# A change to a kernel

A Trainium2 kernel in Tile for eight cores. Each change is traced through the code before it is run; then its result is given, and at the end why.

## The inputs

From the reference program:

~~~python
kernel_name = 'mk_conv_preact_d1_conv_nchw128_846b3b'
_drawn_inputs = setup_float32
def setup_float32(seed: int = 0):
    np.random.seed(seed)
    _w = jnp.asarray
    def _rec_inputs():
        import jax
        import jax.numpy as jnp
        _gk = jax.random.key(0)
        x = -0.0001142 + 0.9999 * jax.random.normal(jax.random.fold_in(_gk, 1), (64, 128, 36, 100), jnp.float32)
        return x
    x = _rec_inputs()
    def _L0_conv_setup():
        import jax, jax.numpy as jnp
        import numpy as np
        B, C, H, W = (64, 128, 36, 100)
        KSZ = 9
        PAD = 4
        key = jax.random.key(0)
        k1, k2 = jax.random.split(key, 2)
        x = jax.random.normal(k1, (B, C, H, W), dtype=jnp.float32)
        kernel = jax.random.normal(k2, (C, KSZ, 1, C), dtype=jnp.float32) * 0.02
        bias = jnp.zeros((C,), dtype=jnp.float32)
        return {'x': x, 'kernel': kernel, 'bias': bias}
    _L0_conv_all = _L0_conv_setup()
    _L0_conv_in = {k: v for k, v in _L0_conv_all.items() if k in ('kernel', 'bias', )}
    del _L0_conv_all
    return {
        "x": x,
        "L0_conv_kernel": _L0_conv_in["kernel"],
        "L0_conv_bias": _L0_conv_in["bias"],
    }
def setup_float32(seed=0):
    import zlib
    import numpy as np
    out = dict(_drawn_inputs(seed))
    spreads = {'L0_conv_bias': (0.0, 0.1)}
    factors = {}
    for name, (base, spread) in spreads.items():
        noise = np.random.default_rng([zlib.crc32(name.encode()), seed]).standard_normal(out[name].shape)
        drawn = base * np.exp(spread * noise) if base else spread * noise
        out[name] = jnp.asarray(drawn.astype(out[name].dtype))
    for name, factor in factors.items():
        out[name] = (out[name] * factor).astype(out[name].dtype)
    return out
def setup_inputs():
    return {k: jnp.asarray(v).astype(jnp.bfloat16) for k, v in setup_float32(0).items()}
~~~

## The kernel

This version passes the check below.

~~~python
import numpy as np
import concourse.bass as bass
from concourse import mybir
from concourse.libnrt import (
    PhysicalAddress,
    get_dma_mask_from_physical,
    logical_to_physical_core_id,
)
DT = mybir.dt.bfloat16
F32 = mybir.dt.float32
ACT = mybir.ActivationFunctionType
ALU = mybir.AluOpType
ENG = mybir.EngineType
B, C, H, W = 64, 128, 36, 100
KS, PAD = 9, 4
NB = 8
WP = W + 2 * PAD
N = H * W
ROUNDS0 = [(0, 3), (3, 6), (6, 12), (12, 18), (18, 27), (27, 36)]
ROUNDS = [(0, 9), (9, 18), (18, 27), (27, 36)]
NLAND = 3
NA = 22 * W
def input_shard_spec():
    return {}
def _routes(arm):
    rank = arm.logical % 8
    base = arm.logical - rank
    phys = [logical_to_physical_core_id(base + r, arm.node_id_4, trn_type="TRN2") for r in range(8)]
    masks = [get_dma_mask_from_physical(p, phys[0]) for p in phys]
    return rank, PhysicalAddress.from_phys(phys[0]), masks
def kernel(tc, ins, outs):
    nc = tc.nc
    x, ker, bias = ins["x"], ins["L0_conv_kernel"], ins["L0_conv_bias"]
    out = outs[0]
    groups = [list(range(8))]
    with (
        tc.sbuf_pool(name="const", bufs=1) as cp,
        tc.sbuf_pool(name="xs", bufs=1) as xp,
        tc.sbuf_pool(name="os", bufs=8) as op,
        tc.sbuf_pool(name="small", bufs=2) as sp,
        tc.psum_pool(name="ps", bufs=3) as pp,
        tc.psum_pool(name="pst", bufs=1) as pstp,
        tc.manual_schedule(engines={ENG.PE, ENG.DVE, ENG.Activation, ENG.SP, ENG.Pool}),
    ):
        pid = nc.sync.partition_id()
        on0 = pid == 0
        wt = cp.tile([C, KS, C], DT, name="wt")
        gt = cp.tile([C, C], F32, name="gt")
        bb = cp.tile([C, 1], DT, name="bb")
        bf = cp.tile([C, 1], F32, name="bf")
        nb = cp.tile([C, 1], F32, name="nb")
        eps = cp.tile([C, 1], F32, name="eps")
        dum = cp.tile([C, 1], F32, name="dum")
        junk = cp.tile([C, N - NA], DT, name="junk")
        zz = cp.tile([C, 512], DT, name="zz")
        xs = [xp.tile([C, N], DT, name=f"x{b}") for b in range(NB)]
        xn = [[xp.tile([C, H, WP], DT, name=f"xn{q}{g}") for g in range(2)] for q in range(2)]
        land = [[xp.tile([C, 2, 900], DT, name=f"ld{s}{r}") for r in range(1, 8)] for s in range(NLAND)]
        stage = [nc.dram_tensor(f"fwd{i}", [C, N], DT) for i in range(2)]
        def load(b, r0, r1, **kw):
            nc.sync.dma_start(
                out=xs[b][:, r0 * W:r1 * W],
                in_=x[bass.ds(pid * NB + b, 1), :, r0:r1, :].rearrange("b c h w -> c (b h w)"), **kw)
        for b in range(2):
            for r0, r1 in ((22, 36), (0, 11), (11, 22)):
                load(b, r0, r1)
            if b == 0:
                nc.scalar.dma_start(out=bb[:], in_=bias[:].rearrange("(c o) -> c o", o=1))
        nc.sync.dma_start(out=wt[:], in_=ker[:, :, 0, :])
        for b in range(2, 4):
            load(b, 0, H)
        fwd = (pid >> 1) == 1
        for i in range(2):
            nc.sync.dma_start(out=stage[i][:, :], in_=x[bass.ds(pid * 2 + i, 1)].rearrange("b c h w -> (b c) (h w)"),
                              cond=fwd, cond_hint=True)
        nc.vector.memset(eps[:], 1e-5)
        nc.vector.memset(zz[:], 0.0)
        nc.scalar.activation(dum[:], eps[:], ACT.Sqrt)
        nc.gpsimd.memset(gt[:], 0.125)
        g3 = gt[:].rearrange("c (a b) -> c a b", b=4)
        nc.gpsimd.affine_select(g3, g3, [[-4, 32], [0, 4]], ALU.is_ge, 0.0, base=0, channel_multiplier=1)
        nc.gpsimd.affine_select(g3, g3, [[4, 32], [0, 4]], ALU.is_ge, 0.0, base=3, channel_multiplier=-1)
        for q in range(2):
            for g in range(2):
                nc.gpsimd.memset(xn[q][g][:, :, 0:PAD], 0.0)
                nc.gpsimd.memset(xn[q][g][:, :, PAD + W:WP], 0.0)
        def warm(n):
            wp = pstp.tile([C, 512], F32, name="warm")
            for _ in range(n):
                nc.tensor.matmul(wp[:], zz[:, 0:C], zz[:], start=True, stop=True)
        class Norm:
            def __init__(self, b, q, g, split):
                self.b, self.q, self.g, self.split = b, q, g, split
                self.nbn = 5 if split else 16
                f = self.nbn
                self.bnt = sp.tile([C, f, 6], F32, name="bn", tag=f"bn{g}{f}")
                self.mom = sp.tile([C, 2], F32, name="mom", tag=f"mom{g}")
                self.acc = sp.tile([C, 2], F32, name="acc", tag=f"acc{g}")
                self.gs = sp.tile([C, 2], F32, name="gs", tag=f"gs{g}")
                for k in ("nv", "sd", "rs", "nm", "nmb"):
                    setattr(self, k, sp.tile([C, 1], F32, name=k, tag=f"{k}{g}"))
            def sums(self):
                nc.scalar.activation(junk[:], xs[self.b][:, NA:], ACT.Copy, scale=2.0 / N, accum_out=self.acc[:, 0:1])
            def squares(self):
                nc.scalar.activation(junk[:], xs[self.b][:, NA:], ACT.Square, scale=float((2.0 / N) ** 0.5), accum_out=self.acc[:, 1:2])
            def bn(self, i):
                n = (NA if self.split else N) // self.nbn
                nc.vector.bn_stats(self.bnt[:, i, :], xs[self.b][:, i * n:(i + 1) * n])
            def aggr(self):
                m = self.mom
                nc.vector.bn_aggr(m[:], self.bnt[:].rearrange("c a b -> c (a b)"))
                nc.vector.scalar_tensor_tensor(m[:, 1:2], m[:, 0:1], m[:, 0:1], m[:, 1:2], ALU.mult, ALU.add)
                if self.split:
                    nc.vector.scalar_tensor_tensor(m[:], m[:], 2.0 * NA / N, self.acc[:], ALU.mult, ALU.add)
                else:
                    nc.vector.tensor_scalar_mul(m[:], m[:], 2.0)
                self.ps = pstp.tile([C, 2], F32, name="pst")
                nc.tensor.matmul(self.ps[:], gt[:], m[:], start=True, stop=True)
            def var(self):
                ps = self.ps
                nc.vector.tensor_copy(self.gs[:], ps[:])
                nc.vector.tensor_scalar(self.nv[:], ps[:, 0:1], ps[:, 0:1], ps[:, 1:2], ALU.mult, ALU.subtract)
                nc.vector.tensor_scalar_min(self.nv[:], self.nv[:], 0.0)
                nc.scalar.activation(self.sd[:], self.nv[:], ACT.Sqrt, bias=eps[:, 0:1], scale=-1.0)
            def scale(self):
                nc.vector.reciprocal(self.rs[:], self.sd[:])
                self.ap(0, 1, "v")
                nc.vector.scalar_tensor_tensor(self.nm[:], self.gs[:, 0:1], -1.0, self.rs[:], ALU.mult, ALU.mult)
                nc.vector.tensor_add(self.nmb[:], self.nm[:], bf[:])
            def ap(self, r0, r1, eng):
                o = xn[self.q][self.g][:, r0:r1, PAD:PAD + W]
                i = xs[self.b][:].rearrange("c (h w) -> c h w", w=W)[:, r0:r1, :]
                if r0 == 0:
                    nc.vector.tensor_scalar(o, i, self.gs[:, 0:1], self.rs[:, 0:1], ALU.subtract, ALU.mult)
                elif eng == "s":
                    nc.scalar.activation(o, i, ACT.Identity, bias=self.nmb[:, 0:1], scale=self.rs[:, 0:1])
                else:
                    e = nc.vector if eng == "v" else nc.gpsimd
                    e.tensor_scalar(o, i, self.rs[:, 0:1], self.nmb[:, 0:1], ALU.mult, ALU.add)
            def steps(self):
                s = [lambda i=i: self.bn(i) for i in range(self.nbn)]
                s += [self.aggr, self.var, self.scale]
                s += [lambda a=a: self.ap(a, a + 7, "s") for a in range(1, H, 7)]
                return s
        nround = [0]
        def send_round(p, r0, r1, o):
            k = nround[0]
            nround[0] += 1
            n = (r1 - r0) * W
            ld = land[k % NLAND]
            nc.sync.dma_start(
                out=out[2 * p:2 * p + 2, :, r0:r1, :].rearrange("b c h w -> c b (h w)"),
                in_=o[:], cond=on0, cond_hint=True,
            )
            lds = [t[:].rearrange("c b f -> c (b f)")[:, 0:2 * n] for t in ld]
            with tc.collective(replica_groups=groups, shared_outs=[t[:] for t in ld], sems=7,
                               stream=k % NLAND, alternate_barrier_sems=True) as cc:
                for arm in tc.SwitchCoreId([ENG.Pool], n=128):
                    rank, pa, masks = _routes(arm)
                    if rank == 0:
                        cc.wait_entry_barrier(synchronizes=[])
                        for r in range(1, 8):
                            cc.wait_inc(cc.sems[r - 1], bin(masks[r]).count("1"), acquire=[ld[r - 1][:]])
                    else:
                        cc.remote_dma(
                            lds[rank - 1], o[:].rearrange("c b f -> c (b f)"),
                            remote_sem=cc.sems[rank - 1], pid=pa.pnc, routing_id=arm.pa.rid,
                            dma_engine_mask=masks[rank],
                        )
            for r in range(1, 8):
                b0 = r * NB + 2 * p
                nc.sync.dma_start(
                    out=out[b0:b0 + 2, :, r0:r1, :].rearrange("b c h w -> c b (h w)"),
                    in_=lds[r - 1].rearrange("c (b f) -> c b f", b=2), cond=on0, cond_hint=True,
                )
            if k == 2:
                for b in range(4, NB):
                    load(b, 0, H, cond=pid > 0, cond_hint=True)
        n0, n1 = (Norm(g, 0, g, True) for g in range(2))
        n0.sums()
        n0.squares()
        for i in range(5):
            n0.bn(i)
        warm(26)
        n0.aggr()
        n1.sums()
        n1.bn(0)
        n0.var()
        n1.bn(1)
        nc.vector.tensor_copy(bf[:], bb[:])
        nc.vector.tensor_scalar_mul(nb[:], bf[:], -1.0)
        n0.scale()
        n1.squares()
        n0.ap(1, 8, "v")
        n0.ap(8, 22, "s")
        n0.ap(22, 36, "p")
        warm(8)
        for i in range(2, 5):
            n1.bn(i)
        def second():
            n1.aggr()
            n1.var()
            n1.scale()
            n1.ap(1, 8, "v")
            n1.ap(8, 22, "s")
            n1.ap(22, 36, "p")
        with tc.collective(replica_groups=groups, shared_outs=[xs[b][:] for b in range(4, NB)], sems=4,
                           stream="x") as cc:
            for arm in tc.SwitchCoreId([ENG.Pool], n=128):
                rank, pa, masks = _routes(arm)
                if rank in (2, 3):
                    for i in range(2):
                        b = 2 * rank + i
                        cc.remote_dma(xs[b][:], stage[i][:, :], remote_sem=cc.sems[b - 4], pid=pa.pnc,
                                      routing_id=arm.pa.rid, dma_engine_mask=masks[rank])
                else:
                    cc.wait_entry_barrier(synchronizes=[])
                if rank == 0:
                    for b in range(4, NB):
                        cc.wait_inc(cc.sems[b - 4], bin(masks[b // 2]).count("1"), acquire=[xs[b][:]])
        fillers = []
        for p in range(NB // 2):
            q = p % 2
            rounds = ROUNDS0 if p == 0 else ROUNDS
            prep = []
            if p + 1 < NB // 2:
                for g in range(2):
                    prep += Norm(2 * p + 2 + g, 1 - q, g, False).steps()
            nprep = len(prep)
            ri, cur, done = 0, None, 0
            for h in range(H):
                r0, r1 = rounds[ri]
                if h == r0:
                    cur = op.tile([C, 2, (r1 - r0) * W], DT, name="o")
                for g in range(2):
                    if p == 0 and h == 0 and g == 1:
                        second()
                    pt = pp.tile([C, W], F32, name=f"pt{g}")
                    for t in range(KS):
                        nc.tensor.matmul(pt[:], wt[:, t, :], xn[q][g][:, h, t:t + W], start=(t == 0), stop=(t == KS - 1))
                    if h + 1 < H:
                        a = xn[q][g][:, h + 1, PAD:PAD + W]
                        nc.vector.scalar_tensor_tensor(a, pt[:], nb[:, 0:1], a, ALU.max, ALU.add)
                    nc.scalar.activation(cur[:, g, (h - r0) * W:(h - r0 + 1) * W], pt[:], ACT.Relu, bias=bf[:, 0:1])
                    while fillers:
                        fillers.pop(0)()
                if (h - r0) % 3 == 2:
                    a0, a1 = h - 2, h + 1
                    def add(cur=cur, p=p, r0=r0, a0=a0, a1=a1):
                        e = nc.vector if p == 0 else nc.gpsimd
                        for g in range(2):
                            oo = cur[:, g, (a0 - r0) * W:(a1 - r0) * W]
                            e.tensor_add(oo, oo, xs[2 * p + g][:, a0 * W:a1 * W])
                    fillers.append(add)
                    if a1 == r1:
                        fillers.append(lambda p=p, r0=r0, r1=r1, cur=cur: send_round(p, r0, r1, cur))
                        ri += 1
                lead = 3 if p == 0 else 0
                want = nprep * max(0, h + 1 - lead) // (H - 2 - lead)
                while done < min(want, nprep):
                    prep[done]()
                    done += 1
        while fillers:
            fillers.pop(0)()
~~~

## The check

Each version is built for the chip and then run in the instruction-level simulator with its race detector on. The run must end, and the outputs must be finite and agree with the reference within bounds. A version can fail by a data race, a semaphore race, a deadlock, NaN or inf, wrong values, a read of memory that it has not written, or a refusal by the build. The simulator fills memory that was never written with NaN and refuses most reads of bytes that still belong to an earlier tile. Tile gives a tile its slot at its first write; tiles of one tag take their slots in the order in which the code first writes them, while other ready work may be reordered; a deadlock over slots is found when the kernel is built.

## Change 1, to the kernel above

~~~diff
--- before.py
+++ after.py
@@ -14,12 +14,21 @@
 B, C, H, W = 64, 128, 36, 100
 KS, PAD = 9, 4
 NB = 8
+NJ = NB // 2
 WP = W + 2 * PAD
 N = H * W
-ROUNDS0 = [(0, 3), (3, 6), (6, 12), (12, 18), (18, 27), (27, 36)]
-ROUNDS = [(0, 9), (9, 18), (18, 27), (27, 36)]
-NLAND = 3
-NA = 22 * W
+FWD0 = 3
+LAG = 5
+CUTS = [2, 5, 8, 11, 14, 18, 22, 27, 31, 36]
+for _j in range(1, 4):
+    CUTS += [36 * _j + d for d in (5, 10, 15, 20, 25, 31, 36)]
+CUTS += [149]
+MAXR = 12
+BNL = 200
+NLAND = 4
+BN = 460
+ACT_COLS = [[(0, 650), (1110, 1760)], [(0, 900), (900, 1760)]]
+DVE_COLS = [[650, 1760, 2220, 2680, 3140], [1760, 2220, 2680, 3140]]
 def input_shard_spec():
     return {}
 def _routes(arm):
@@ -28,6 +37,8 @@
     phys = [logical_to_physical_core_id(base + r, arm.node_id_4, trn_type="TRN2") for r in range(8)]
     masks = [get_dma_mask_from_physical(p, phys[0]) for p in phys]
     return rank, PhysicalAddress.from_phys(phys[0]), masks
+def _arrivals(masks, ranks):
+    return sum(bin(masks[r]).count("1") for r in ranks)
 def kernel(tc, ins, outs):
     nc = tc.nc
     x, ker, bias = ins["x"], ins["L0_conv_kernel"], ins["L0_conv_bias"]
@@ -46,40 +57,49 @@
         on0 = pid == 0
         wt = cp.tile([C, KS, C], DT, name="wt")
         gt = cp.tile([C, C], F32, name="gt")
+        gta = [cp.tile([C, C], F32, name=f"gta{g}") for g in range(2)]
         bb = cp.tile([C, 1], DT, name="bb")
         bf = cp.tile([C, 1], F32, name="bf")
         nb = cp.tile([C, 1], F32, name="nb")
-        eps = cp.tile([C, 1], F32, name="eps")
         dum = cp.tile([C, 1], F32, name="dum")
-        junk = cp.tile([C, N - NA], DT, name="junk")
+        acc = cp.tile([C, 4, 3], F32, name="acc")
+        junk = cp.tile([C, 1760], DT, name="junk")
         zz = cp.tile([C, 512], DT, name="zz")
         xs = [xp.tile([C, N], DT, name=f"x{b}") for b in range(NB)]
         xn = [[xp.tile([C, H, WP], DT, name=f"xn{q}{g}") for g in range(2)] for q in range(2)]
-        land = [[xp.tile([C, 2, 900], DT, name=f"ld{s}{r}") for r in range(1, 8)] for s in range(NLAND)]
-        stage = [nc.dram_tensor(f"fwd{i}", [C, N], DT) for i in range(2)]
-        def load(b, r0, r1, **kw):
+        land = [[xp.tile([C, m, MAXR * W], DT, name=f"ld{s}{m}") for m in (3, 4)] for s in range(NLAND)]
+        stage = [cp.tile([C, N // 4], DT, name=f"stage{i}") for i in range(2)]
+        outv = out.rearrange("(r b) c h w -> b c r (h w)", b=NB)
+        def load(b, c0, c1, **kw):
             nc.sync.dma_start(
-                out=xs[b][:, r0 * W:r1 * W],
-                in_=x[bass.ds(pid * NB + b, 1), :, r0:r1, :].rearrange("b c h w -> c (b h w)"), **kw)
-        for b in range(2):
-            for r0, r1 in ((22, 36), (0, 11), (11, 22)):
-                load(b, r0, r1)
-            if b == 0:
-                nc.scalar.dma_start(out=bb[:], in_=bias[:].rearrange("(c o) -> c o", o=1))
+                out=xs[b][:, c0:c1],
+                in_=x[bass.ds(pid * NB + b, 1)].rearrange("b c h w -> c (b h w)")[:, c0:c1], **kw)
+        nc.scalar.dma_start(out=bb[:], in_=bias[:].rearrange("(c o) -> c o", o=1))
+        for c0, c1 in ((0, 1110), (1110, 2220), (2220, 3140), (3140, N)):
+            load(0, c0, c1)
+        load(1, 0, 2220)
         nc.sync.dma_start(out=wt[:], in_=ker[:, :, 0, :])
-        for b in range(2, 4):
-            load(b, 0, H)
+        load(1, 2220, N)
+        load(2, 0, N)
         fwd = (pid >> 1) == 1
-        for i in range(2):
-            nc.sync.dma_start(out=stage[i][:, :], in_=x[bass.ds(pid * 2 + i, 1)].rearrange("b c h w -> (b c) (h w)"),
-                              cond=fwd, cond_hint=True)
-        nc.vector.memset(eps[:], 1e-5)
+        def stage_load(f):
+            b = 4 + 2 * (f // 4)
+            nc.sync.dma_start(
+                out=stage[f % 2][:],
+                in_=x[bass.ds((pid & 1) + b, 1)].rearrange("b c h w -> c (b h w)")[:, (f % 4) * 900:(f % 4 + 1) * 900],
+                cond=fwd, cond_hint=True)
         nc.vector.memset(zz[:], 0.0)
-        nc.scalar.activation(dum[:], eps[:], ACT.Sqrt)
-        nc.gpsimd.memset(gt[:], 0.125)
+        nc.vector.memset(acc[:], 0.0)
+        nc.vector.memset(dum[:], 1.0)
+        nc.scalar.activation(dum[:], dum[:], ACT.Sqrt)
+        nc.gpsimd.memset(gt[:], 0.25)
         g3 = gt[:].rearrange("c (a b) -> c a b", b=4)
         nc.gpsimd.affine_select(g3, g3, [[-4, 32], [0, 4]], ALU.is_ge, 0.0, base=0, channel_multiplier=1)
         nc.gpsimd.affine_select(g3, g3, [[4, 32], [0, 4]], ALU.is_ge, 0.0, base=3, channel_multiplier=-1)
+        for g in range(2):
+            nc.gpsimd.tensor_scalar(gta[g][:], gt[:], float(len(DVE_COLS[g]) * BN) / N, 0.0, ALU.mult, ALU.add)
+        nc.gpsimd.tensor_copy(bf[:], bb[:])
+        nc.gpsimd.tensor_scalar(nb[:], bf[:], -1.0, 0.0, ALU.mult, ALU.add)
         for q in range(2):
             for g in range(2):
                 nc.gpsimd.memset(xn[q][g][:, :, 0:PAD], 0.0)
@@ -89,44 +109,61 @@
             for _ in range(n):
                 nc.tensor.matmul(wp[:], zz[:, 0:C], zz[:], start=True, stop=True)
         class Norm:
-            def __init__(self, b, q, g, split):
-                self.b, self.q, self.g, self.split = b, q, g, split
-                self.nbn = 5 if split else 16
-                f = self.nbn
-                self.bnt = sp.tile([C, f, 6], F32, name="bn", tag=f"bn{g}{f}")
-                self.mom = sp.tile([C, 2], F32, name="mom", tag=f"mom{g}")
-                self.acc = sp.tile([C, 2], F32, name="acc", tag=f"acc{g}")
-                self.gs = sp.tile([C, 2], F32, name="gs", tag=f"gs{g}")
-                for k in ("nv", "sd", "rs", "nm", "nmb"):
+            def __init__(self, b, q, g, first):
+                self.b, self.q, self.g, self.first = b, q, g, first
+                self.cols = DVE_COLS[g] if first else list(range(0, N, BNL))
+                self.nc = BN if first else BNL
+                f = len(self.cols)
+                self.bnt = sp.tile([C, f, 6], F32, name="bn", tag=f"bn{f}{g}")
+                self.mom = sp.tile([C, 3], F32, name="mom", tag=f"mom{g}")
+                self.gs = sp.tile([C, 1], F32, name="gs", tag=f"gs{g}")
+                for k in ("tv", "sd", "rs", "nm", "nmb"):
                     setattr(self, k, sp.tile([C, 1], F32, name=k, tag=f"{k}{g}"))
-            def sums(self):
-                nc.scalar.activation(junk[:], xs[self.b][:, NA:], ACT.Copy, scale=2.0 / N, accum_out=self.acc[:, 0:1])
-            def squares(self):
-                nc.scalar.activation(junk[:], xs[self.b][:, NA:], ACT.Square, scale=float((2.0 / N) ** 0.5), accum_out=self.acc[:, 1:2])
+                self.ps = None
+            def sums(self, i):
+                c0, c1 = ACT_COLS[self.g][i]
+                a = acc[:, 2 * self.g + i, :]
+                nc.scalar.activation(junk[:, 0:c1 - c0], xs[self.b][:, c0:c1], ACT.Copy, scale=1.0 / N, accum_out=a[:, 0:1])
+            def squares(self, i):
+                c0, c1 = ACT_COLS[self.g][i]
+                a = acc[:, 2 * self.g + i, :]
+                nc.scalar.activation(junk[:, 0:c1 - c0], xs[self.b][:, c0:c1], ACT.Square, scale=float((1.0 / N) ** 0.5), accum_out=a[:, 1:2])
+            def acc_mm(self, i):
+                if i == 0:
+                    self.ps = pstp.tile([C, 3], F32, name="pst")
+                nc.tensor.matmul(self.ps[:], gt[:], acc[:, 2 * self.g + i, :], start=(i == 0), stop=False)
             def bn(self, i):
-                n = (NA if self.split else N) // self.nbn
-                nc.vector.bn_stats(self.bnt[:, i, :], xs[self.b][:, i * n:(i + 1) * n])
+                c0 = self.cols[i]
+                nc.vector.bn_stats(self.bnt[:, i, :], xs[self.b][:, c0:c0 + self.nc])
             def aggr(self):
+                nc.vector.bn_aggr(self.mom[:, 0:2], self.bnt[:].rearrange("c a b -> c (a b)"))
+            def msq(self):
                 m = self.mom
-                nc.vector.bn_aggr(m[:], self.bnt[:].rearrange("c a b -> c (a b)"))
-                nc.vector.scalar_tensor_tensor(m[:, 1:2], m[:, 0:1], m[:, 0:1], m[:, 1:2], ALU.mult, ALU.add)
-                if self.split:
-                    nc.vector.scalar_tensor_tensor(m[:], m[:], 2.0 * NA / N, self.acc[:], ALU.mult, ALU.add)
-                else:
-                    nc.vector.tensor_scalar_mul(m[:], m[:], 2.0)
-                self.ps = pstp.tile([C, 2], F32, name="pst")
-                nc.tensor.matmul(self.ps[:], gt[:], m[:], start=True, stop=True)
-            def var(self):
+                nc.vector.tensor_mul(m[:, 2:3], m[:, 0:1], m[:, 0:1])
+            def mm(self):
+                if not self.first:
+                    self.ps = pstp.tile([C, 3], F32, name="pst")
+                w = gta[self.g] if self.first else gt
+                nc.tensor.matmul(self.ps[:], w[:], self.mom[:], start=not self.first, stop=True)
+            def var1(self):
                 ps = self.ps
-                nc.vector.tensor_copy(self.gs[:], ps[:])
-                nc.vector.tensor_scalar(self.nv[:], ps[:, 0:1], ps[:, 0:1], ps[:, 1:2], ALU.mult, ALU.subtract)
-                nc.vector.tensor_scalar_min(self.nv[:], self.nv[:], 0.0)
-                nc.scalar.activation(self.sd[:], self.nv[:], ACT.Sqrt, bias=eps[:, 0:1], scale=-1.0)
-            def scale(self):
+                nc.vector.tensor_scalar(self.tv[:], ps[:, 0:1], ps[:, 0:1], ps[:, 1:2], ALU.mult, ALU.subtract)
+                nc.vector.tensor_copy(self.gs[:], ps[:, 0:1])
+            def var2(self):
+                nc.vector.scalar_tensor_tensor(self.tv[:], self.ps[:, 2:3], 1e-5, self.tv[:], ALU.add, ALU.subtract)
+            def var3(self):
+                nc.vector.tensor_scalar_max(self.tv[:], self.tv[:], 1e-5)
+                nc.scalar.activation(self.sd[:], self.tv[:], ACT.Sqrt)
+            def rstd(self):
                 nc.vector.reciprocal(self.rs[:], self.sd[:])
+            def row0(self):
                 self.ap(0, 1, "v")
+            def shift1(self):
                 nc.vector.scalar_tensor_tensor(self.nm[:], self.gs[:, 0:1], -1.0, self.rs[:], ALU.mult, ALU.mult)
+            def shift2(self):
                 nc.vector.tensor_add(self.nmb[:], self.nm[:], bf[:])
+            def tail(self):
+                return [self.var1, self.var2, self.var3, self.rstd, self.row0, self.shift1, self.shift2]
             def ap(self, r0, r1, eng):
                 o = xn[self.q][self.g][:, r0:r1, PAD:PAD + W]
                 i = xs[self.b][:].rearrange("c (h w) -> c h w", w=W)[:, r0:r1, :]
@@ -138,127 +175,196 @@
                     e = nc.vector if eng == "v" else nc.gpsimd
                     e.tensor_scalar(o, i, self.rs[:, 0:1], self.nmb[:, 0:1], ALU.mult, ALU.add)
             def steps(self):
-                s = [lambda i=i: self.bn(i) for i in range(self.nbn)]
-                s += [self.aggr, self.var, self.scale]
-                s += [lambda a=a: self.ap(a, a + 7, "s") for a in range(1, H, 7)]
+                s = [lambda i=i: self.bn(i) for i in range(len(self.cols))]
+                s += [self.aggr, self.msq, self.mm] + self.tail()
+                s += [lambda a=a: self.ap(a, a + 5, "s") for a in range(1, H, 5)]
                 return s
         nround = [0]
-        def send_round(p, r0, r1, o):
+        opened = []
+        unread = []
+        far = []
+        def open_round():
             k = nround[0]
             nround[0] += 1
-            n = (r1 - r0) * W
             ld = land[k % NLAND]
-            nc.sync.dma_start(
-                out=out[2 * p:2 * p + 2, :, r0:r1, :].rearrange("b c h w -> c b (h w)"),
-                in_=o[:], cond=on0, cond_hint=True,
-            )
-            lds = [t[:].rearrange("c b f -> c (b f)")[:, 0:2 * n] for t in ld]
-            with tc.collective(replica_groups=groups, shared_outs=[t[:] for t in ld], sems=7,
-                               stream=k % NLAND, alternate_barrier_sems=True) as cc:
-                for arm in tc.SwitchCoreId([ENG.Pool], n=128):
-                    rank, pa, masks = _routes(arm)
-                    if rank == 0:
-                        cc.wait_entry_barrier(synchronizes=[])
-                        for r in range(1, 8):
-                            cc.wait_inc(cc.sems[r - 1], bin(masks[r]).count("1"), acquire=[ld[r - 1][:]])
-                    else:
+            f = k - FWD0
+            pieces = []
+            if 0 <= f < 8:
+                pieces = [xs[4 + 2 * (f // 4) + i][:, (f % 4) * 900:(f % 4 + 1) * 900] for i in range(2)]
+            cm = tc.collective(replica_groups=groups, shared_outs=[t[:] for t in ld] + pieces, sems=3 if k else 18,
+                               stream=k % NLAND, alternate_barrier_sems=True)
+            opened.append((cm, cm.__enter__(), ld, f, pieces))
+        def send_round(o, parts, last):
+            cm, cc, ld, f, pieces = opened.pop()
+            offs = [0]
+            for _, r0, r1 in parts:
+                offs.append(offs[-1] + (r1 - r0) * W)
+            n = offs[-1]
+            for (b, r0, r1), c in zip(parts, offs):
+                nc.sync.dma_start(out=out[b, :, r0:r1, :].rearrange("c h w -> c (h w)"),
+                                  in_=o[:, c:c + (r1 - r0) * W], cond=on0, cond_hint=True)
+            unread.append((cc, [o[:]] + ([stage[f % 2][:]] if pieces else []), bool(pieces)))
+            waits = list(unread) if last else unread[:-2]
+            del unread[:len(waits)]
+            def read_out(w, rank, masks):
+                c, srcs, two = w
+                both = two and rank in (2, 3)
+                c.wait_inc(c.sems[-1], _arrivals(masks, [rank] * (2 if both else 1)),
+                           acquire_for_writing=srcs if both else srcs[:1], block_collective=True)
+            for arm in tc.SwitchCoreId([ENG.Pool], n=128):
+                rank, pa, masks = _routes(arm)
+                if rank:
+                    for w in waits:
+                        if w[0] is not cc:
+                            read_out(w, rank, masks)
+                if rank == 0:
+                    cc.wait_entry_barrier(synchronizes=[])
+                    near = [1, 2, 3] + ([2, 3] if pieces else [])
+                    cc.wait_inc(cc.sems[-3:][0], _arrivals(masks, near), acquire=[ld[0][:]] + pieces)
+                    cc.wait_inc(cc.sems[-3:][1], _arrivals(masks, range(4, 8)), acquire=[ld[1][:]])
+                else:
+                    i = rank // 4
+                    cc.remote_dma(
+                        ld[i][:, rank - (1, 4)[i], 0:n], o[:],
+                        remote_sem=cc.sems[-3:][i], pid=pa.pnc, routing_id=arm.pa.rid,
+                        dma_engine_mask=masks[rank], local_sem=cc.sems[-3:][2],
+                    )
+                    if pieces and rank in (2, 3):
                         cc.remote_dma(
-                            lds[rank - 1], o[:].rearrange("c b f -> c (b f)"),
-                            remote_sem=cc.sems[rank - 1], pid=pa.pnc, routing_id=arm.pa.rid,
-                            dma_engine_mask=masks[rank],
+                            pieces[rank - 2], stage[f % 2][:],
+                            remote_sem=cc.sems[-3:][0], pid=pa.pnc, routing_id=arm.pa.rid,
+                            dma_engine_mask=masks[rank], local_sem=cc.sems[-3:][2],
                         )
-            for r in range(1, 8):
-                b0 = r * NB + 2 * p
-                nc.sync.dma_start(
-                    out=out[b0:b0 + 2, :, r0:r1, :].rearrange("b c h w -> c b (h w)"),
-                    in_=lds[r - 1].rearrange("c (b f) -> c b f", b=2), cond=on0, cond_hint=True,
-                )
-            if k == 2:
-                for b in range(4, NB):
-                    load(b, 0, H, cond=pid > 0, cond_hint=True)
+                    if last:
+                        read_out(waits[-1], rank, masks)
+            cm.__exit__(None, None, None)
+            def store(i):
+                a, e = ((1, 4), (4, 8))[i]
+                for (b, r0, r1), c in zip(parts, offs):
+                    nc.sync.dma_start(out=outv[b, :, a:e, r0 * W:r1 * W], in_=ld[i][:, :, c:c + (r1 - r0) * W],
+                                      cond=on0, cond_hint=True)
+            store(0)
+            if far:
+                far.pop()()
+            far.append(lambda: store(1))
+            if 0 <= f < 6:
+                stage_load(f + 2)
+            if last:
+                far.pop()()
+            else:
+                open_round()
+        def late_load(j, a):
+            for g in range(2):
+                load(2 * j + g, a * 900, (a + 1) * 900, cond=pid > 0, cond_hint=True)
         n0, n1 = (Norm(g, 0, g, True) for g in range(2))
-        n0.sums()
-        n0.squares()
+        for i in range(2):
+            n0.sums(i)
+            n0.squares(i)
         for i in range(5):
             n0.bn(i)
-        warm(26)
+        warm(18)
+        n0.acc_mm(0)
+        n0.acc_mm(1)
+        warm(2)
         n0.aggr()
-        n1.sums()
+        n0.msq()
+        n0.mm()
+        n1.sums(0)
         n1.bn(0)
-        n0.var()
-        n1.bn(1)
-        nc.vector.tensor_copy(bf[:], bb[:])
-        nc.vector.tensor_scalar_mul(nb[:], bf[:], -1.0)
-        n0.scale()
-        n1.squares()
-        n0.ap(1, 8, "v")
-        n0.ap(8, 22, "s")
-        n0.ap(22, 36, "p")
-        warm(8)
-        for i in range(2, 5):
-            n1.bn(i)
-        def second():
-            n1.aggr()
-            n1.var()
-            n1.scale()
-            n1.ap(1, 8, "v")
-            n1.ap(8, 22, "s")
-            n1.ap(22, 36, "p")
-        with tc.collective(replica_groups=groups, shared_outs=[xs[b][:] for b in range(4, NB)], sems=4,
-                           stream="x") as cc:
-            for arm in tc.SwitchCoreId([ENG.Pool], n=128):
-                rank, pa, masks = _routes(arm)
-                if rank in (2, 3):
-                    for i in range(2):
-                        b = 2 * rank + i
-                        cc.remote_dma(xs[b][:], stage[i][:, :], remote_sem=cc.sems[b - 4], pid=pa.pnc,
-                                      routing_id=arm.pa.rid, dma_engine_mask=masks[rank])
-                else:
-                    cc.wait_entry_barrier(synchronizes=[])
-                if rank == 0:
-                    for b in range(4, NB):
-                        cc.wait_inc(cc.sems[b - 4], bin(masks[b // 2]).count("1"), acquire=[xs[b][:]])
-        fillers = []
-        for p in range(NB // 2):
-            q = p % 2
-            rounds = ROUNDS0 if p == 0 else ROUNDS
-            prep = []
-            if p + 1 < NB // 2:
+        n0.var1()
+        n0.var2()
+        n0.var3()
+        n1.squares(0)
+        n1.sums(1)
+        n0.rstd()
+        n0.row0()
+        n0.shift1()
+        n0.shift2()
+        n0.ap(1, 3, "v")
+        n0.ap(3, 10, "p")
+        n0.ap(10, 18, "p")
+        warm(5)
+        def piece(a):
+            load(3, a * 900, (a + 1) * 900)
+        def ap(n, r0, r1, e):
+            return lambda: n.ap(r0, r1, e)
+        hooks = {
+            0: [lambda: n1.bn(1), lambda: warm(1)],
+            1: [lambda: n1.bn(2), lambda: n1.squares(1), lambda: warm(1), lambda: piece(0)],
+            2: [lambda: n1.bn(3), n1.aggr, n1.msq, ap(n0, 18, 24, "s"), lambda: warm(1), lambda: stage_load(0)],
+            3: [lambda: n1.acc_mm(0), lambda: n1.acc_mm(1), n1.mm, n1.var1, n1.var2, n1.var3, lambda: piece(1)],
+            4: [n1.rstd, n1.row0, n1.shift1, n1.shift2, ap(n1, 1, 3, "v"), ap(n1, 3, 8, "s"), lambda: warm(1),
+                lambda: stage_load(1)],
+            5: [ap(n1, 8, 13, "s"), lambda: piece(2)],
+            6: [ap(n0, 24, 30, "s")],
+            7: [ap(n1, 13, 18, "s"), lambda: piece(3)],
+            8: [ap(n0, 30, 36, "s")],
+            9: [ap(n1, 18, 24, "s")],
+            10: [ap(n1, 24, 30, "s")],
+            11: [ap(n1, 30, 36, "s")],
+        }
+        for a, (i, k) in enumerate(zip((5, 7, 11, 14), (16, 20, 24, 28))):
+            for j, at in ((2, i), (3, k)):
+                hooks.setdefault(at, []).append(lambda j=j, a=a: late_load(j, a))
+        end = NJ * H
+        prep = [[], []]
+        done = [0, 0]
+        pending = []
+        win = None
+        prev = 0
+        cuts = list(CUTS)
+        def add_x(o, p, e):
+            b, r0, r1, c, added = p
+            oo = o[:, c + (added - r0) * W:c + (r1 - r0) * W]
+            p[4] = r1
+            return lambda: e.tensor_add(oo, oo, xs[b][:, added * W:r1 * W])
+        def flush():
+            while pending:
+                pending.pop(0)()
+        open_round()
+        for i in range(end + LAG):
+            if i == prev:
+                parts, c = {}, 0
                 for g in range(2):
-                    prep += Norm(2 * p + 2 + g, 1 - q, g, False).steps()
-            nprep = len(prep)
-            ri, cur, done = 0, None, 0
-            for h in range(H):
-                r0, r1 = rounds[ri]
-                if h == r0:
-                    cur = op.tile([C, 2, (r1 - r0) * W], DT, name="o")
-                for g in range(2):
-                    if p == 0 and h == 0 and g == 1:
-                        second()
-                    pt = pp.tile([C, W], F32, name=f"pt{g}")
-                    for t in range(KS):
-                        nc.tensor.matmul(pt[:], wt[:, t, :], xn[q][g][:, h, t:t + W], start=(t == 0), stop=(t == KS - 1))
-                    if h + 1 < H:
-                        a = xn[q][g][:, h + 1, PAD:PAD + W]
-                        nc.vector.scalar_tensor_tensor(a, pt[:], nb[:, 0:1], a, ALU.max, ALU.add)
-                    nc.scalar.activation(cur[:, g, (h - r0) * W:(h - r0 + 1) * W], pt[:], ACT.Relu, bias=bf[:, 0:1])
-                    while fillers:
-                        fillers.pop(0)()
-                if (h - r0) % 3 == 2:
-                    a0, a1 = h - 2, h + 1
-                    def add(cur=cur, p=p, r0=r0, a0=a0, a1=a1):
-                        e = nc.vector if p == 0 else nc.gpsimd
-                        for g in range(2):
-                            oo = cur[:, g, (a0 - r0) * W:(a1 - r0) * W]
-                            e.tensor_add(oo, oo, xs[2 * p + g][:, a0 * W:a1 * W])
-                    fillers.append(add)
-                    if a1 == r1:
-                        fillers.append(lambda p=p, r0=r0, r1=r1, cur=cur: send_round(p, r0, r1, cur))
-                        ri += 1
-                lead = 3 if p == 0 else 0
-                want = nprep * max(0, h + 1 - lead) // (H - 2 - lead)
-                while done < min(want, nprep):
-                    prep[done]()
-                    done += 1
-        while fillers:
-            fillers.pop(0)()
+                    a, e = max(prev - LAG * g, 0), min(cuts[0] - LAG * g, end)
+                    if e > a:
+                        j = a // H
+                        parts[g] = [2 * j + g, a % H, a % H, c, a % H]
+                        c += (e - a) * W
+                win = (op.tile([C, c], DT, name="o"), parts)
+            for g in range(2):
+                r = i - LAG * g
+                if not 0 <= r < end:
+                    continue
+                j, h = divmod(r, H)
+                q = j % 2
+                if h == 0:
+                    prep[g] = Norm(2 * j + g + 2, 1 - q, g, False).steps() if j + 1 < NJ else []
+                    done[g] = 0
+                p = win[1][g]
+                pt = pp.tile([C, W], F32, name=f"pt{g}")
+                for t in range(KS):
+                    nc.tensor.matmul(pt[:], wt[:, t, :], xn[q][g][:, h, t:t + W], start=(t == 0), stop=(t == KS - 1))
+                if h + 1 < H:
+                    a = xn[q][g][:, h + 1, PAD:PAD + W]
+                    nc.vector.scalar_tensor_tensor(a, pt[:], nb[:, 0:1], a, ALU.max, ALU.add)
+                c = p[3] + (h - p[1]) * W
+                nc.scalar.activation(win[0][:, c:c + W], pt[:], ACT.Relu, bias=bf[:, 0:1])
+                p[2] = h + 1
+                flush()
+                if p[2] - p[4] == 3 or i + 1 == cuts[0]:
+                    pending.append(add_x(win[0], p, nc.vector if i < 14 else nc.gpsimd))
+                lead = 8 if j == 0 else 1
+                n = len(prep[g])
+                want = n * max(0, h + 1 - lead) // (H - 1 - lead)
+                while done[g] < min(want, n):
+                    prep[g][done[g]]()
+                    done[g] += 1
+            if i + 1 == cuts[0]:
+                pending.append(lambda o=win[0], q=[tuple(p[:3]) for _, p in sorted(win[1].items())], z=len(cuts) == 1: send_round(o, q, z))
+                prev = cuts.pop(0)
+            if i < LAG:
+                flush()
+            for f in hooks.get(i, ()):
+                f()
+        flush()
~~~

### Trace

1. Hunks in order.
 - Constants: `CUTS`, `LAG=5`, `MAXR=12`, `NLAND=4`, `BN`, `BNL`, column lists.
 - `_arrivals`: sums mask bits.
 - Tiles: `gta` and `acc` added, `eps` removed, `junk` resized; `land` becomes two tiles per slot; `stage` moves from DRAM to two SBUF tiles of 900 columns.
 - Loads: split by columns; `stage_load(f)`.
 - Setup: `gt` 0.25; `bf`, `nb` on Pool.
 - `Norm`: three-column moments, PSUM accumulation of `acc`.
 - `open_round`/`send_round`: the forward of images 4 to 7 rides in rounds 3 to 10, with local semaphores.
 - Main loop: image g=1 runs five rows behind g=0.

2. Space. Bytes per partition: xs 57600, xn 31104, land 4*7*2400 = 67200, os 8*2400 = 19200, stage 3600, junk 3520, wt 2304, gt and gta 1536, zz 1024, small about 3000. The sum is near 190100 against about 212992. PSUM: pt0 and pt1 take 3 banks each, pst one, warm one: eight. Both fit.

3. Windows. Cut 2: g=0 rows 0..2, g=1 none. Cut 8: g=0 rows 5..8, g=1 rows 0..3. Cut 31 to 36: g=0 rows 31..36, g=1 rows 26..31. Cut 41: g=0 rows 0..5 of j=1, g=1 rows 31..36 of j=0. No part crosses an image. The widest is 6+6 rows, 1200 columns, equal to `MAXR*W`. The last, 144 to 149, holds only g=1. `add_x` freezes its slice when appended, and `send_round` receives copied triples. Closed.

4. Do the statistics agree? For image 0, ACT covers 0..650 and 1110..1760, and DVE five blocks of 460: 1300+2300 = 3600. For image 1: 1760+4*460 = 3600. `gta` scales by the DVE fraction. PSUM columns hold mean, E[x²] partly as variance, and the fraction times mean². `var1` gives mean² − ps1, and `var2` gives ps2+1e-5−tv: variance plus epsilon. `acc` column 2 is zeroed by `nc.vector.memset(acc[:], 0.0)`. `var2` has one PSUM tensor input. Closed.

5. Does `start=False` in `mm` accumulate properly? The first product is `start=(i == 0)`, which clears the bank's bits and sets its columns; two more add. `warm(2)` between them writes another bank. The Trainium skill's PSUM page makes the clear local to a bank and its quadrants. Closed.

6. One pst slot, two lagged norms. A step list has 18+3+7+7 = 35 entries; `mm` is entry 20 and `var2` entry 22. For j=0, `want` is 22 at h=24 and 23 at h=25; for j≥1, mm comes at h=21 and var2 at h=23. g=1 follows five iterations later, after g=0's last read. At h=35 all 35 are done. Closed: no slot cycle.

7. Are normalized rows ready? n0 rows 18..24 come at hook 2, 24..30 at 6, 30..36 at 8; g=0 reaches row 18 at iteration 17. n1 rows 0..8 come at hook 4, before g=1 begins at iteration 5; later rows at 5, 7, 9, 10 and 11 lead their reads. `xs[3]` is complete at hook 7, and its statistics begin at iteration 13. Closed.

8. Late loads against forwarded pieces. Round 3 opens after round 2's send, in iteration 8; `late_load(2, 0)` is at 5. Rounds 4, 5, 6 open at about 11, 14, 18; their loads are at 7, 11, 14. Rounds 7 to 10 open at about 22, 27, 31, 36; loads at 16, 20, 24, 28. Each precedes the collective that names its columns. Round 10 ends near iteration 41, long before image 6 is normalized at 73. Closed.

9. Landing tiles. Round k uses slot k%4. `store(0)` follows at once and `store(1)` one round later through `far`. Slot k%4 reopens after round k+3's send, which is after both. Closed.

10. Semaphores. Rank 0 waits for ranks 1,2,3 plus 2,3 again when `pieces` exist, matching two DMAs by each of ranks 2 and 3. Rank 2 waits in `read_out` for twice its own mask. Counts agree. `sems=3 if k else 18` with `[-3:]` picks the last three; how the builder recycles semaphores is not printed, so nothing rests on that.

11. Source reuse of `o`. `waits = unread[:-2]`: at round k the read of round k−2 is waited with `acquire_for_writing`. The pool has eight slots, so `o` of round k returns at k+8, six rounds after its wait. Closed.

12. Source reuse of `stage`. There are two buffers, `stage[f % 2]`. In round 3 (f=0), rank 2 executes `cc.remote_dma(pieces[rank - 2], stage[f % 2][:], ... local_sem=cc.sems[-3:][2])`, which reads `stage[0]`. At the end of the same `send_round`, `if 0 <= f < 6: stage_load(f + 2)` runs with f+2=2 and writes `stage[2 % 2]`, again `stage[0]`, by SP. Which wait covers round 3's read of it?

13. `unread.append((cc, [o[:]] + ([stage[f % 2][:]] ...)))` enters round 3 in the list, but `unread[:-2]` then yields only round 1. Round 3 is waited in `send_round` for round 5, on Pool. The load into `stage[0]` is written two rounds before that wait. Rank 2's Pool has only issued the DMA by then. `store(0)` and `store(1)` are skipped there by `cond=on0` and wait for no local read.

14. Could something else order it? The Trainium skill's DMA page says nothing orders two DMAs except the completion semaphore, and full arrival is what counts; the read and the load come from different issuers. The completion increment of this read goes to `local_sem`, whose only consumer is `read_out`. If the builder kept a second local completion of its own, the load would be held; no printed line shows one, and listing `stage` under `acquire_for_writing` says the grant comes from that wait. The same overlap repeats for f=1..5 on ranks 2 and 3.

15. Does the later wait hang instead? In round 5 Pool waits for round 3's reads, which finish by themselves, then sends `stage[0]` with f=2. Nothing there waits on itself. Correct counts and no cycle remain, so the fault is an unordered overwrite, not a deadlock.

16. Ranking. Geometry, statistics, PSUM and landing slots close. The open access is `stage_load(f + 2)` overwriting a buffer whose remote read of the same round is waited for only two rounds later. The race detector would meet it on ranks 2 and 3 in round 3. The remaining doubt is whether the builder holds the source by an unseen completion. The forecast is a data race.

Verdict before the run: it fails with a data race (chance of passing: 42 in 100).

### Result

The version failed with a data race.

~~~text
concourse.bass_interp.WorkerRaceCondition: Worker process crashed during simulation: 3 (exit code 1), 4 (exit code 1)
Worker 3 raised bass_rust.RaceCondition: Single-core race (core 2)
WRITE(stage0_147) without proper synchronization with prior op READ(stage0_147) that updates collective_8_88 to 32, but this WRITE only waited on collective_8_88 >= 0. The prior op reads the source of core 2's remote-DMA group 8: 0 of 1 directions arrived. Both are SDMA packets (numbered per (queue, engine) ring, over the whole run, in the order their producers registered them): prior is packets on hostgen queue block 1 (after this core's REBASE #1) engines 0,1,2,3,4,5,6,7,8,9,10,11,12,13,14,15 (#8 on engine 0); current is packets on HWDGE queue of SP (qSPDynamicHW) engines 0,1,2,3,4,5,6,7,8,9 [cut]
Prior Instruction I-1183 :  PL RemoteDMAHostgenTriggerAnt out=[dt.bfloat16@x4_131_set:[[3600, 128], [1, 900]]] in=[dt.bfloat16@stage0_147_set:[[900, 128], [1, 900]]] local_sem_update=SyncUpdate(sync_type='semaphore', id=109, ant_name='collective_8_88', update_mode='sem-add-imm', update_value=16, update_reg=None) dma_engine_masks=[65535] alu_ops=[0] n_srcs=[1] n_dsts=[1] dst_core_ids=[4] dst_routing_ids=[0] dst_write_sems=[107] dst_write_sem_names=['collective_6_88'] src_core_ids=[256] src_read_sems=[256] src_read_sem_names=['']  layer=timed_kernel
Current Instruction I-1476 :  SP DMACopy wait:S[DMAHW3_88]>=64 out=[dt.bfloat16@stage0_147_set:[[900, 128], [1, 900]], R64[SP_bcreg0_lo:SP_bcreg0_hi]] in=[dt.bfloat16@x_set:R[SP_tmp_27245][[3600, 128], [1, 900]], R64[SP_bcreg0_lo:SP_bcreg0_hi]] queue=qSPDynamicHW mode=Copy oob_is_err=False cce_op=AluOpType.bypass single_packet=False ant_dge_precooked=True  update:S[DMAHW3_88]+=16 layer=timed_kernel
Prior Instruction Traceback:
File "kernel.py", line 354, in kernel
flush()
File "kernel.py", line 323, in flush
pending.pop(0)()
~~~

## Trying a fix

Steps 12 to 14 found this fault. The prior I-1183 is core 2's read of stage0_147 in round 3, raising collective_8_88 to 32; the current I-1476 is stage_load(2), which waited for >= 0. Four stage buffers put each load behind the existing two-round wait.

~~~diff
--- before.py
+++ after.py
@@ -69,5 +69,5 @@
         xn = [[xp.tile([C, H, WP], DT, name=f"xn{q}{g}") for g in range(2)] for q in range(2)]
         land = [[xp.tile([C, m, MAXR * W], DT, name=f"ld{s}{m}") for m in (3, 4)] for s in range(NLAND)]
-        stage = [cp.tile([C, N // 4], DT, name=f"stage{i}") for i in range(2)]
+        stage = [cp.tile([C, N // 4], DT, name=f"stage{i}") for i in range(4)]
         outv = out.rearrange("(r b) c h w -> b c r (h w)", b=NB)
         def load(b, c0, c1, **kw):
@@ -86,5 +86,5 @@
             b = 4 + 2 * (f // 4)
             nc.sync.dma_start(
-                out=stage[f % 2][:],
+                out=stage[f % 4][:],
                 in_=x[bass.ds((pid & 1) + b, 1)].rearrange("b c h w -> c (b h w)")[:, (f % 4) * 900:(f % 4 + 1) * 900],
                 cond=fwd, cond_hint=True)
@@ -204,5 +204,5 @@
                 nc.sync.dma_start(out=out[b, :, r0:r1, :].rearrange("c h w -> c (h w)"),
                                   in_=o[:, c:c + (r1 - r0) * W], cond=on0, cond_hint=True)
-            unread.append((cc, [o[:]] + ([stage[f % 2][:]] if pieces else []), bool(pieces)))
+            unread.append((cc, [o[:]] + ([stage[f % 4][:]] if pieces else []), bool(pieces)))
             waits = list(unread) if last else unread[:-2]
             del unread[:len(waits)]
@@ -232,5 +232,5 @@
                     if pieces and rank in (2, 3):
                         cc.remote_dma(
-                            pieces[rank - 2], stage[f % 2][:],
+                            pieces[rank - 2], stage[f % 4][:],
                             remote_sem=cc.sems[-3:][0], pid=pa.pnc, routing_id=arm.pa.rid,
                             dma_engine_mask=masks[rank], local_sem=cc.sems[-3:][2],
~~~

The send with f reads stage[f % 4]; load f+2 then writes the buffer read by f-2, whose wait that same send has already declared. Loads 2 and 3 meet fresh buffers. Two more tiles add 3600 bytes, giving about 193700 of about 212800. Counts and waits stay. The remaining risk is a second fault hidden in later rounds, such as recycled semaphores or different totals in the arms. Chance of passing: 66 in 100.

The patched version passed the check.

The pass confirms the order that the patch supplies, in the simulator; it was not run on a chip. It cures the fault and gives up only 3600 bytes per partition: the two-load lead and the two-round lag stay. "each load" is too wide: loads 4 to 7 refill buffers behind the wait, while loads 0 to 3 meet fresh ones. `unread[:-1]` with `stage_load(f + 1)` for f=1..6 is another place, untested.

## Why change 1 failed

The `wait_inc` in `read_out` makes this core's later writes of the buffers in `acquire_for_writing=` wait for the count, whichever engine issues them. With `block_collective=True` it also runs as a wait on Pool and holds that collective's later sends, signals and waits. Neither holds an SP load that is written before it, as `stage_load(2)` is. Before the change each DRAM `stage` was written once, so no load could follow a send's read. A chip could be harmed: the Trainium skill's DMA page orders two DMAs only by completion semaphore, so ranks 2 and 3 could send the wrong columns.

The trace in hindsight. The forecast was right. Steps 12 and 13 decided it, and they hold: in round 3 the list holds rounds 1, 2 and 3, `unread[:-2]` yields round 1, and round 3 is waited in round 5. The counts of steps 3, 6 and 8 hold too: 35 list entries with `mm` at 20 and `var2` at 22 counting from 0, the widest window 1200 columns, the late loads before rounds 3 to 10. Step 14's doubt, an unseen local completion, is settled: the only wait printed on the load is on a semaphore that the load itself also raises, and the detector finds that it does not cover the read. Step 10 left semaphore recycling to the builder; the patched version passes with it unchanged. The trace named no second fault, and the run showed none.

To carry over. When the source buffer of a remote send with `local_sem=` is reloaded, find the line that announces the send's read count for that buffer and check that it precedes the reload in program order, counting the lag of any deferred list against the number of buffers.
